# A change to a kernel

A Trainium2 kernel in Tile. Each change is traced through the code before it is run; then its result is given, and at the end why.

## The inputs

From the reference program:

~~~python
kernel_name = 'mk_xattn_ffn_d2_seqx_r4_b32a1e'
~~~

The reference program's inputs, by name, type and shape:

~~~text
x: float32 [32, 128, 256]
ctx_1024: float32 [32, 128, 256]
mask_BxSxS2_ik1: int32 [32, 128, 128]
L0_ffn_w_gate: float32 [768, 256]
L0_ffn_w_up: float32 [768, 256]
L0_ffn_w_down: float32 [256, 768]
L1_xattn_Wq: float32 [256, 1024]
L1_xattn_bq: float32 [1024]
L1_xattn_Wk: float32 [256, 1024]
L1_xattn_bk: float32 [1024]
L1_xattn_Wv: float32 [256, 1024]
L1_xattn_bv: float32 [1024]
L1_xattn_Wo: float32 [1024, 256]
L1_xattn_bo: float32 [256]
L1_xattn_ln_gamma: float32 [256]
L1_xattn_ln_beta: float32 [256]
L1_ffn_W1: float32 [8, 256, 1024]
L1_ffn_b1: float32 [8, 1024]
L1_ffn_W2: float32 [8, 1024, 256]
L1_ffn_b2: float32 [8, 256]
L1_ffn_Wr: float32 [256, 8]
L1_ffn_br: float32 [8]
~~~

## The kernel

This version passes the check below.

~~~python
from contextlib import ExitStack
import concourse.bass as bass
import concourse.tile as tile
from concourse import bass_isa, mybir
from concourse.masks import make_identity
from concourse._compat import with_exitstack
F32 = mybir.dt.float32
I32 = mybir.dt.int32
U32 = mybir.dt.uint32
I16 = mybir.dt.int16
U16 = mybir.dt.uint16
AF = mybir.ActivationFunctionType
ALU = mybir.AluOpType
AX = mybir.AxisListType
PSUM = bass.MemoryType.PSUM
DRAM = bass.MemoryType.DRAM
P = 128
EPS = 1e-5
QMAX = 32767.0
TINY = 1e-12
TWO16 = 65536.0
def bc(ap, axis, n):
    u = ap.unsqueeze(axis)
    shape = list(u.shape)
    shape[axis] = n
    return u.to_broadcast(shape)
@with_exitstack
def tile_xattn_ffn_d2(
    ctx: ExitStack,
    tc: tile.TileContext,
    x,
    cx,
    mask,
    w_gate,
    w_up,
    w_down,
    wq,
    bq,
    wk,
    bk,
    wv,
    bv,
    wo,
    bo,
    gamma,
    beta,
    w1b,
    w2,
    b2,
    wr,
    br,
    out,
):
    nc = tc.nc
    B, S, D = x.shape
    KD = D // P
    H0 = 16
    HD0 = D // H0
    I0 = w_gate.shape[0]
    M0 = I0 // P
    HD1 = 64
    D1 = H0 * HD1
    M1 = D1 // P
    E = b2.shape[0]
    FF = 1024
    MF = FF // P
    NB = (B * S - E) // P + E
    dram = ctx.enter_context(tc.tile_pool(name="dram", bufs=1, space=DRAM))
    x1_d = dram.tile([B, P, D], F32, name="x1_d")
    x2_d = dram.tile([B, P, D], F32, name="x2_d")
    xn_d = dram.tile([B * P, D], F32, name="xn_d")
    ys_d = dram.tile([NB * P, D], F32, name="ys_d")
    const = ctx.enter_context(tc.tile_pool(name="const", bufs=1, side="left"))
    small = ctx.enter_context(tc.tile_pool(name="small", bufs=4, side="left"))
    ident = const.tile([P, P], F32, name="ident")
    make_identity(nc, ident)
    neghalf = const.tile([P, 4], F32, name="neghalf")
    nc.gpsimd.memset(neghalf, -0.5)
    kacc = const.tile([E, D], F32, name="kacc")
    def ln_stats(tiles, n, tag):
        mv = small.tile([P, n, 2], F32, tag=f"mv{tag}", name=f"mv{tag}")
        for i, t in enumerate(tiles):
            st = small.tile([P, 6], F32, tag=f"st{tag}", name=f"st{tag}")
            nc.vector.bn_stats(st, t)
            nc.vector.bn_aggr(mv[:, i, :], st)
        ve = small.tile([P, n], F32, tag=f"ve{tag}", name=f"ve{tag}")
        nc.vector.tensor_scalar_add(ve, mv[:, :, 1], EPS)
        rstd = small.tile([P, n], F32, tag=f"rs{tag}", name=f"rs{tag}")
        nc.gpsimd.tensor_tensor(rstd, ve, neghalf[:, :n], ALU.pow)
        return mv, rstd
    def ln_apply(dst, src, mv, rstd, i):
        nc.vector.tensor_scalar(
            dst, src, mv[:, i, 0:1], rstd[:, i : i + 1], ALU.subtract, ALU.mult
        )
    def global_absmax(parts, name):
        m = const.tile([P, 1], F32, name=f"m_{name}")
        nc.vector.tensor_reduce(m, parts, AX.X, ALU.max)
        g = const.tile([P, 1], F32, name=f"g_{name}")
        nc.gpsimd.partition_all_reduce(g, m, P, bass_isa.ReduceOp.max)
        return g
    def scale_of(g, factor, name):
        s = const.tile([P, 1], F32, name=f"s_{name}")
        nc.vector.tensor_scalar(s, g, factor / QMAX, TINY, ALU.mult, ALU.max)
        i = const.tile([P, 1], F32, name=f"i_{name}")
        nc.vector.reciprocal(i, s)
        return s, i
    xqp = tc.tile_pool(name="xqp", bufs=1, side="right")
    xqT = xqp.__enter__().tile([P, KD, B * P], F32, name="xqT")
    wpool = tc.tile_pool(name="w0", bufs=1, side="left")
    wp = wpool.__enter__()
    wuT = wp.tile([P, KD, I0], F32, name="wuT")
    wgT = wp.tile([P, KD, I0], F32, name="wgT")
    wdT = wp.tile([P, M0, D], F32, name="wdT")
    with (
        tc.tile_pool(name="xn1p", bufs=1, side="left") as xnp,
        tc.tile_pool(name="aload", bufs=2, side="left") as ld,
        tc.tile_pool(name="awork", bufs=2, side="left") as wk_,
        tc.tile_pool(name="a_sc", bufs=2, space=PSUM) as psc,
        tc.tile_pool(name="a_pt", bufs=2, space=PSUM) as ppt,
        tc.tile_pool(name="a_o", bufs=1, space=PSUM) as po,
        tc.tile_pool(name="a_tr", bufs=1, space=PSUM) as ptr,
    ):
        xn1 = xnp.tile([P, B, D], F32, name="xn1")
        amax_x = xnp.tile([P, B], F32, name="amax_x")
        hpc = P // HD0
        bmask = xnp.tile([P, hpc], F32, name="bmask")
        nc.gpsimd.memset(bmask, HD0**-0.5)
        nc.gpsimd.affine_select(
            out=bmask, in_=bmask, pattern=[[-HD0, hpc]], compare_op=ALU.is_ge,
            fill=0.0, base=0, channel_multiplier=1,
        )
        nc.gpsimd.affine_select(
            out=bmask, in_=bmask, pattern=[[HD0, hpc]], compare_op=ALU.is_ge,
            fill=0.0, base=HD0 - 1, channel_multiplier=-1,
        )
        other = xnp.tile([P, E, E], F32, name="other")
        nc.gpsimd.memset(other, 1.0)
        nc.gpsimd.affine_select(
            out=other, in_=other, pattern=[[1, E], [-1, E]], compare_op=ALU.not_equal,
            fill=0.0, base=0, channel_multiplier=0,
        )
        ones8 = xnp.tile([E, E], F32, name="ones8")
        nc.gpsimd.memset(ones8, 1.0)
        groups = B // 4
        def load(g):
            xg = ld.tile([P, 4, D], F32, tag="xg", name="xg")
            nc.sync.dma_start(out=xg, in_=x[4 * g : 4 * g + 4].rearrange("b s d -> s b d"))
            cg = ld.tile([P, 4, D], F32, tag="cg", name="cg")
            nc.sync.dma_start(out=cg, in_=cx[4 * g : 4 * g + 4].rearrange("b s d -> s b d"))
            mg = ld.tile([P, 4, P], I32, tag="mg", name="mg")
            nc.sync.dma_start(out=mg, in_=mask[4 * g : 4 * g + 4].rearrange("b q k -> q b k"))
            return xg, cg, mg
        first = load(0)
        def lpbq(w, dst, name):
            no, ni = w.shape
            a, nb = no // P, ni // 32
            wt = ld.tile([P, a, ni], F32, tag="wt", name=f"wt_{name}")
            nc.scalar.dma_start(out=wt, in_=w.rearrange("(a p) i -> p a i", p=P))
            flat = wt.rearrange("p a (n k) -> p (a n) k", k=32)
            sc = small.tile([P, a * nb], F32, tag="wsc", name=f"wsc_{name}")
            nc.vector.tensor_reduce(sc, flat, AX.X, ALU.max, apply_absolute_value=True)
            nc.vector.tensor_scalar(sc, sc, 1.0 / 7.0, TINY, ALU.mult, ALU.max)
            inv = small.tile([P, a * nb], F32, tag="winv", name=f"winv_{name}")
            nc.vector.reciprocal(inv, sc)
            wi = ld.tile([P, a * nb, 32], I16, tag="wi", name=f"wi_{name}")
            nc.vector.tensor_tensor(wi, flat, bc(inv, 2, 32), ALU.mult)
            nc.vector.tensor_scalar(wi, wi, 7.0, -8.0, ALU.min, ALU.max)
            nc.vector.tensor_tensor(flat, wi, bc(sc, 2, 32), ALU.mult)
            for k in range(ni // P):
                for a0 in range(0, a, 4):
                    n = min(4, a - a0)
                    ps = ppt.tile([P, 4, P], F32, tag="pt", name="ps_w")
                    for i in range(n):
                        nc.tensor.transpose(
                            ps[:, i, :], wt[:, a0 + i, k * P : (k + 1) * P], ident
                        )
                    nc.scalar.copy(
                        dst[:, k, a0 * P : (a0 + n) * P],
                        ps[:, :n, :].rearrange("p i o -> p (i o)"),
                    )
        lpbq(w_up, wuT, "u")
        lpbq(w_gate, wgT, "g")
        lpbq(w_down, wdT, "d")
        b2s = xnp.tile([E, D], F32, name="b2s")
        nc.scalar.dma_start(out=b2s, in_=b2)
        rb1 = xnp.tile([P, E, MF], F32, name="rb1")
        nc.scalar.dma_start(
            out=rb1, in_=w1b.rearrange("(e p) f -> p e f", p=P)[:, :, KD * FF :]
        )
        nc.vector.tensor_scalar_max(rb1, rb1, 0.0)
        ps_k = po.tile([P, 512], F32, tag="o", name="ps_b2")
        nc.tensor.matmul(ps_k[:E, :D], lhsT=ones8, rhs=b2s, start=True, stop=True)
        nc.vector.tensor_copy(kacc, ps_k[:E, :D])
        def unrouted(e):
            w2e = ld.tile([P, MF, D], F32, tag="w2e", name="w2e", bufs=1)
            nc.scalar.dma_start(
                out=w2e, in_=w2[e * P : (e + 1) * P, :].rearrange("p (c d) -> p c d", d=D)
            )
            lt = wk_.tile([P, MF, E], F32, tag="lt", name="lt")
            nc.vector.tensor_tensor(
                lt, bc(rb1[:, e, :], 2, E), bc(other[:, e, :], 1, MF), ALU.mult
            )
            ps = ptr.tile([P, 512], F32, tag="tr", name="ps_r")
            for c in range(MF):
                nc.tensor.matmul(
                    ps[:E, :D], lhsT=lt[:, c, :], rhs=w2e[:, c, :],
                    start=(c == 0), stop=(c == MF - 1),
                )
            nc.vector.tensor_tensor(kacc, ps[:E, :D], kacc, ALU.add)
        loaded = {0: first}
        def pre(b):
            g, i = divmod(b, 4)
            if i == 0:
                xg, cg, mg = loaded.pop(g)
                if g + 1 < groups:
                    loaded[g + 1] = load(g + 1)
                mneg = wk_.tile([P, 4, P], F32, tag="mneg", name="mneg")
                nc.gpsimd.tensor_scalar_mul(mneg, mg, -10000.0)
                mv, rstd = ln_stats([xg[:, n, :] for n in range(4)], 4, "a")
                grp.update(xg=xg, cg=cg, mneg=mneg, mv=mv, rstd=rstd)
            xg, cg = grp["xg"], grp["cg"]
            xn = wk_.tile([P, D], F32, tag="xn", name="xn")
            ln_apply(xn, xg[:, i, :], grp["mv"], grp["rstd"], i)
            tr = ptr.tile([P, 4, P], F32, tag="tr", name="tr")
            for k in range(KD):
                nc.tensor.transpose(tr[:, k, :], xn[:, k * P : (k + 1) * P], ident)
                nc.tensor.transpose(tr[:, 2 + k, :], cg[:, i, k * P : (k + 1) * P], ident)
            qkT = wk_.tile([P, 4, P], F32, tag="qkT", name="qkT")
            nc.vector.tensor_copy(qkT, tr)
            kblk = wk_.tile([P, KD, hpc, P], F32, tag="kblk", name="kblk")
            for k in range(KD):
                nc.gpsimd.tensor_tensor(
                    kblk[:, k], bc(qkT[:, 2 + k, :], 1, hpc), bc(bmask, 2, P), ALU.mult
                )
            sums = small.tile([P, H0], F32, tag="sums", name="sums")
            return dict(
                x=xg[:, i, :], c=cg[:, i, :], mneg=grp["mneg"][:, i, :], qkT=qkT, kblk=kblk,
                sums=sums, pr={},
            )
        def scores(s, k):
            sc_ps = psc.tile([P, hpc, P], F32, tag="sc", name="sc_ps")
            for j in range(0, hpc, 4):
                nc.tensor.matmul(
                    sc_ps[:, j : j + 4, :], lhsT=s["qkT"][:, k, :],
                    rhs=s["kblk"][:, k, j : j + 4, :], start=True, stop=True,
                )
            sc = wk_.tile([P, hpc, P], F32, tag="sc", name="sc")
            nc.vector.tensor_tensor(sc, sc_ps, bc(s["mneg"], 1, hpc), ALU.add)
            nmax = small.tile([P, hpc], F32, tag="nmax", name="nmax")
            nc.vector.tensor_reduce(nmax, sc, AX.X, ALU.max, negate=True)
            pr = wk_.tile([P, hpc, P], F32, tag="pr", name="pr")
            for h in range(hpc):
                hh = k * hpc + h
                nc.scalar.activation(
                    pr[:, h, :], sc[:, h, :], AF.Exp, bias=nmax[:, h : h + 1],
                    accum_out=s["sums"][:, hh : hh + 1],
                )
            s["pr"][k] = pr
        def values(s, k):
            pr = s["pr"].pop(k)
            prT = wk_.tile([P, hpc, P], F32, tag="prT", name="prT")
            for j in range(0, hpc, 4):
                pt = ppt.tile([P, 4, P], F32, tag="pt", name="pt")
                for h in range(4):
                    nc.tensor.transpose(pt[:, h, :], pr[:, j + h, :], ident)
                if j == 0:
                    nc.scalar.copy(prT[:, j : j + 4, :], pt)
                else:
                    nc.vector.tensor_copy(prT[:, j : j + 4, :], pt)
            if k == 0:
                s["o"] = po.tile([P, 512], F32, tag="o", name="o_ps")
            for h in range(hpc):
                cols = slice((k * hpc + h) * HD0, (k * hpc + h + 1) * HD0)
                nc.tensor.matmul(
                    s["o"][:, cols], lhsT=prT[:, h, :], rhs=s["c"][:, cols],
                    start=True, stop=True,
                )
        def finish(s, b):
            rsum = small.tile([P, H0], F32, tag="rsum", name="rsum")
            nc.vector.reciprocal(rsum, s["sums"])
            x1 = wk_.tile([P, D], F32, tag="x1", name="x1")
            nc.vector.tensor_tensor(
                x1.rearrange("p (h d) -> p h d", d=HD0),
                s["o"][:, :D].rearrange("p (h d) -> p h d", d=HD0),
                bc(rsum, 2, HD0), ALU.mult,
            )
            nc.gpsimd.tensor_tensor(x1, x1, s["x"], ALU.add)
            nc.sync.dma_start(out=x1_d[b], in_=x1)
            mv1, rstd1 = ln_stats([x1], 1, "b")
            ln_apply(xn1[:, b, :], x1, mv1, rstd1, 0)
            nc.vector.tensor_reduce(
                amax_x[:, b : b + 1], xn1[:, b, :], AX.X, ALU.max,
                apply_absolute_value=True,
            )
        grp = {}
        states = {0: pre(0)}
        scores(states[0], 0)
        for b in range(B):
            for k in range(KD):
                if k == 0 and b + 1 < B:
                    states[b + 1] = pre(b + 1)
                nb, nk = divmod(b * KD + k + 1, KD)
                if nb < B:
                    scores(states[nb], nk)
                values(states[b], k)
            finish(states.pop(b), b)
            if b % 4 == 3 and b // 4 < E:
                unrouted(b // 4)
        s_x, i_x = scale_of(global_absmax(amax_x, "x"), 1.0, "x")
        for b in range(B):
            q16 = wk_.tile([P, D], I16, tag="q16", name="q16")
            nc.vector.tensor_scalar_mul(q16, xn1[:, b, :], i_x)
            xq = wk_.tile([P, D], F32, tag="xq", name="xq")
            nc.scalar.activation(xq, q16, AF.Copy, scale=s_x)
            pt = ppt.tile([P, 4, P], F32, tag="pt", name="pt_x")
            for k in range(KD):
                nc.tensor.transpose(pt[:, k, :], xq[:, k * P : (k + 1) * P], ident)
            nc.vector.tensor_copy(xqT[:, :, b * P : (b + 1) * P], pt[:, :KD, :])
    TB = 512
    NT = B * P // TB
    with (
        tc.tile_pool(name="u16p", bufs=1, side="left") as up,
        tc.tile_pool(name="r1p", bufs=NT, side="left") as rp,
        tc.tile_pool(name="b_mm", bufs=4, space=PSUM) as pmm,
        tc.tile_pool(name="b_dn", bufs=3, space=PSUM) as pdn,
    ):
        HM = M0 // 2
        amax = {
            n: up.tile([P, NT, 2], F32, name=f"amax_{n}") for n in ("u", "g", "s", "o")
        }
        def absmax(n, t, r):
            for i in range(2):
                nc.vector.tensor_reduce(
                    amax[n][:, t, i : i + 1], r[:, i * HM : (i + 1) * HM, :], AX.XY,
                    ALU.max, apply_absolute_value=True,
                )
        def project(wT, n):
            tiles = []
            for t in range(NT):
                r = rp.tile([P, M0, TB], F32, tag="r1", name="r1")
                for m in range(M0):
                    ps = pmm.tile([P, TB], F32, tag="mm", name="ps_mm")
                    for k in range(KD):
                        nc.tensor.matmul(
                            ps, lhsT=wT[:, k, m * P : (m + 1) * P],
                            rhs=xqT[:, k, t * TB : (t + 1) * TB],
                            start=(k == 0), stop=(k == KD - 1),
                        )
                    nc.scalar.copy(r[:, m, :], ps)
                absmax(n, t, r)
                tiles.append(r)
            return tiles
        def flat(a):
            return a.rearrange("p t i -> p (t i)")
        ups = project(wuT, "u")
        s_u, i_u = scale_of(global_absmax(flat(amax["u"]), "u"), 1.0, "u")
        u16 = []
        for t in range(NT):
            u = up.tile([P, M0, TB], I16, tag=f"u16_{t}", name=f"u16_{t}")
            nc.vector.tensor_scalar_mul(u, ups[t], i_u)
            u16.append(u)
        gates = project(wgT, "g")
        xqp.__exit__(None, None, None)
        s_g, i_g = scale_of(global_absmax(flat(amax["g"]), "g"), 1.0, "g")
        with tc.tile_pool(name="bel", bufs=2, side="right") as el:
            for t in range(NT):
                for i in range(2):
                    r = gates[t][:, i * HM : (i + 1) * HM, :]
                    g16 = el.tile([P, HM, TB], I16, tag="g16", name="g16")
                    nc.vector.tensor_scalar_mul(g16, r, i_g)
                    sig = el.tile([P, HM, TB], F32, tag="sig", name="sig")
                    nc.scalar.activation(sig, g16, AF.Sigmoid, scale=s_g)
                    s16 = el.tile([P, HM, TB], U16, tag="s16", name="s16")
                    nc.vector.tensor_scalar_mul(s16, sig, TWO16)
                    nc.vector.scalar_tensor_tensor(r, g16, s_g, s16, ALU.mult, ALU.mult)
                absmax("s", t, gates[t])
            s_s, i_s = scale_of(global_absmax(flat(amax["s"]), "s"), 1.0 / TWO16, "s")
            k_s = const.tile([P, 1], F32, name="k_s")
            nc.vector.tensor_scalar_mul(k_s, i_s, 1.0 / TWO16)
            for t in range(NT):
                for i in range(2):
                    r = gates[t][:, i * HM : (i + 1) * HM, :]
                    g16 = el.tile([P, HM, TB], I16, tag="g16", name="gs16")
                    nc.vector.tensor_scalar_mul(g16, r, k_s)
                    nc.vector.scalar_tensor_tensor(
                        r, g16, s_s, u16[t][:, i * HM : (i + 1) * HM, :], ALU.mult, ALU.mult
                    )
                absmax("o", t, gates[t])
        g_o = const.tile([P, 1], F32, name="g_ou")
        nc.vector.tensor_tensor(
            g_o, global_absmax(flat(amax["o"]), "o"), s_u, ALU.mult
        )
        s_o, i_o = scale_of(g_o, 1.0, "o")
        k_o = const.tile([P, 1], F32, name="k_o")
        nc.vector.tensor_tensor(k_o, i_o, s_u, ALU.mult)
        with tc.tile_pool(name="bdn", bufs=2, side="right") as dn:
            for t in range(NT):
                for i in range(2):
                    cols = slice(i * 256, (i + 1) * 256)
                    b0 = t * 4 + i * 2
                    x1 = dn.tile([P, 2, D], F32, tag="x1", name="x1r")
                    nc.sync.dma_start(out=x1, in_=x1_d[b0 : b0 + 2].rearrange("b s d -> s b d"))
                    o16 = dn.tile([P, M0, 256], I16, tag="o16", name="o16")
                    nc.vector.tensor_scalar_mul(o16, gates[t][:, :, cols], k_o)
                    oq = dn.tile([P, M0, 256], F32, tag="oq", name="oq")
                    nc.scalar.activation(oq, o16, AF.Copy, scale=s_o)
                    x2 = dn.tile([P, 2, D], F32, tag="x2", name="x2")
                    ps = pdn.tile([P, 2, D], F32, tag="dn", name="ps_dn")
                    for j in range(2):
                        for m in range(M0):
                            nc.tensor.matmul(
                                ps[:, j, :], lhsT=oq[:, m, j * P : (j + 1) * P],
                                rhs=wdT[:, m, :], start=(m == 0), stop=(m == M0 - 1),
                            )
                    nc.vector.tensor_tensor(x2, ps, x1, ALU.add)
                    nc.sync.dma_start(out=x2_d[b0 : b0 + 2].rearrange("b s d -> s b d"), in_=x2)
    wpool.__exit__(None, None, None)
    res = ctx.enter_context(tc.tile_pool(name="res", bufs=1, side="left"))
    x3 = res.tile([P, B, D], F32, name="x3")
    onehot = res.tile([P, B, E], F32, name="onehot")
    iota_i = res.tile([P, P], I32, name="iota_i")
    nc.gpsimd.iota(iota_i, pattern=[[1, P]], base=0, channel_multiplier=0)
    iota = res.tile([P, P], F32, name="iota")
    nc.vector.tensor_copy(iota, iota_i)
    with (
        tc.tile_pool(name="cw", bufs=1, side="left") as cw,
        tc.tile_pool(name="cqkv", bufs=2, side="left") as qkv,
        tc.tile_pool(name="cld", bufs=2, side="left") as ld,
        tc.tile_pool(name="cwork", bufs=2, side="left") as wk_,
        tc.tile_pool(name="c_mm", bufs=2, space=PSUM) as pmm,
        tc.tile_pool(name="c_sc", bufs=1, space=PSUM) as psc,
        tc.tile_pool(name="c_pt", bufs=2, space=PSUM) as ppt,
        tc.tile_pool(name="c_o", bufs=2, space=PSUM) as po,
    ):
        wq_s = cw.tile([P, KD, D1], F32, name="wq_s")
        wk_s = cw.tile([P, KD, D1], F32, name="wk_s")
        wv_s = cw.tile([P, KD, D1], F32, name="wv_s")
        for t_, w_ in ((wq_s, wq), (wk_s, wk), (wv_s, wv)):
            nc.scalar.dma_start(out=t_, in_=w_.rearrange("(k p) n -> p k n", p=P))
        wo_s = cw.tile([P, M1, D], F32, name="wo_s")
        nc.scalar.dma_start(out=wo_s, in_=wo.rearrange("(m p) d -> p m d", p=P))
        wr_s = cw.tile([P, KD, E], F32, name="wr_s")
        nc.scalar.dma_start(out=wr_s, in_=wr.rearrange("(k p) e -> p k e", p=P))
        bqk = cw.tile([P, 2, M1], F32, name="bqk")
        with nc.allow_non_contiguous_dma(reason="biases by partition, 4 KB each"):
            nc.scalar.dma_start(out=bqk[:, 0, :], in_=bq.rearrange("(m p) -> p m", p=P))
            nc.scalar.dma_start(out=bqk[:, 1, :], in_=bk.rearrange("(m p) -> p m", p=P))
        rows = {}
        for n, v in (("bv", bv), ("bo", bo), ("gamma", gamma), ("beta", beta), ("br", br)):
            rows[n] = cw.tile([P, v.shape[0]], F32, name=f"row_{n}")
            nc.scalar.dma_start(out=rows[n], in_=v.partition_broadcast(P))
        G = 2
        TG = G * P
        def load_c(g):
            b0 = g * G
            x2 = ld.tile([P, G, D], F32, tag="x2", name="x2c")
            nc.sync.dma_start(out=x2, in_=x2_d[b0 : b0 + G].rearrange("b s d -> s b d"))
            cg = ld.tile([P, G, D], F32, tag="cg", name="cgc")
            nc.sync.dma_start(out=cg, in_=cx[b0 : b0 + G].rearrange("b s d -> s b d"))
            return x2, cg
        def project_c(g, x2, cg, s):
            r = wk_.tile([P, G, D], F32, tag="r", name="r")
            mv, rstd = ln_stats([x2[:, i, :] for i in range(G)], G, "c")
            for i in range(G):
                ln_apply(r[:, i, :], x2[:, i, :], mv, rstd, i)
            rb = wk_.tile([P, G, D], F32, tag="rb", name="rb")
            nc.gpsimd.tensor_tensor(rb, r, bc(rows["bo"], 1, G), ALU.add)
            rT = wk_.tile([P, KD, TG], F32, tag="rT", name="rT")
            cT = wk_.tile([P, KD, TG], F32, tag="cT", name="cT")
            qT = qkv.tile([P, M1, TG], F32, tag="qT", name="qT")
            kT = qkv.tile([P, M1, TG], F32, tag="kT", name="kT")
            v = qkv.tile([P, G, D1], F32, tag="v", name="v")
            s.update(x2=x2, rb=rb, qT=qT, kT=kT, v=v)
            for src, dst in ((cg, cT), (r, rT)):
                pt = pmm.tile([P, KD, TG], F32, tag="mm", name="pt_c")
                for k in range(KD):
                    for i in range(G):
                        nc.tensor.transpose(
                            pt[:, k, i * P : (i + 1) * P],
                            src[:, i, k * P : (k + 1) * P], ident,
                        )
                nc.vector.tensor_copy(dst, pt)
            yield
            for m in range(M1):
                ps = pmm.tile([P, 2, TG], F32, tag="mm", name="ps_qk")
                for j, (w_, src) in enumerate(((wk_s, cT), (wq_s, rT))):
                    for k in range(KD):
                        nc.tensor.matmul(
                            ps[:, j, :], lhsT=w_[:, k, m * P : (m + 1) * P],
                            rhs=src[:, k, :], start=(k == 0), stop=(k == KD - 1),
                        )
                nc.scalar.activation(
                    kT[:, m, :], ps[:, 0, :], AF.Identity, bias=bqk[:, 1, m : m + 1]
                )
                nc.vector.tensor_scalar(
                    qT[:, m, :], ps[:, 1, :], bqk[:, 0, m : m + 1], HD1**-0.5,
                    ALU.add, ALU.mult,
                )
                yield
            for i in range(G):
                for n in range(0, D1, 512):
                    ps = pmm.tile([P, 512], F32, tag="mm", name="ps_v")
                    for k in range(KD):
                        nc.tensor.matmul(
                            ps, lhsT=cT[:, k, i * P : (i + 1) * P],
                            rhs=wv_s[:, k, n : n + 512],
                            start=(k == 0), stop=(k == KD - 1),
                        )
                    nc.vector.tensor_tensor(
                        v[:, i, n : n + 512], ps, rows["bv"][:, n : n + 512], ALU.add
                    )
                    yield
        def scores_c(s, i, hf, u):
            tok = slice(i * P, (i + 1) * P)
            pr = wk_.tile([P, 8, P], F32, tag="pr", name="pr_c")
            sums = small.tile([P, 8], F32, tag="sumsc", name="sumsc")
            u.update(pr=pr, sums=sums)
            scs = [psc.tile([P, 4, P], F32, tag=f"sc{p}", name=f"sc_c{p}") for p in range(2)]
            for mm in range(4):
                m = hf * 4 + mm
                for par in range(2):
                    half = slice(par * HD1, (par + 1) * HD1)
                    nc.tensor.matmul(
                        scs[par][:, mm, :], lhsT=s["qT"][half, m, tok],
                        rhs=s["kT"][half, m, tok], start=True, stop=True,
                    )
            for par in range(2):
                nmax = small.tile([P, 4], F32, tag="nmaxc", name="nmaxc")
                nc.vector.tensor_reduce(nmax, scs[par], AX.X, ALU.max, negate=True)
                for mm in range(4):
                    h = 2 * mm + par
                    nc.scalar.activation(
                        pr[:, h, :], scs[par][:, mm, :], AF.Exp, bias=nmax[:, mm : mm + 1],
                        accum_out=sums[:, h : h + 1],
                    )
        def transpose_c(u):
            rsum = small.tile([P, 8], F32, tag="rsumc", name="rsumc")
            nc.vector.reciprocal(rsum, u["sums"])
            prT = wk_.tile([P, 8, P], F32, tag="prT", name="prT_c")
            u.update(prT=prT)
            pr = u["pr"]
            for j, eng in ((0, nc.vector), (4, nc.gpsimd)):
                eng.tensor_tensor(
                    pr[:, j : j + 4, :], pr[:, j : j + 4, :], bc(rsum[:, j : j + 4], 2, P),
                    ALU.mult,
                )
            for j in range(0, 8, 4):
                pt = ppt.tile([P, 4, P], F32, tag="pt", name="pt_p")
                for h in range(4):
                    nc.tensor.transpose(pt[:, h, :], pr[:, j + h, :], ident)
                if j == 0:
                    nc.scalar.copy(prT[:, j : j + 4, :], pt)
                else:
                    nc.vector.tensor_copy(prT[:, j : j + 4, :], pt)
        def values_c(s, i, hf, u, oT):
            o_ps = po.tile([P, 4, P], F32, tag="o", name="o_c")
            for mm in range(4):
                for par in range(2):
                    c0 = (hf * 8 + 2 * mm + par) * HD1
                    nc.tensor.matmul(
                        o_ps[par * HD1 : (par + 1) * HD1, mm, :],
                        lhsT=s["v"][:, i, c0 : c0 + HD1], rhs=u["prT"][:, 2 * mm + par, :],
                        start=True, stop=True,
                    )
            nc.scalar.copy(oT[:, hf * 4 : hf * 4 + 4, :], o_ps)
        def finish_c(s, b, oT):
            i = b % G
            y_ps = po.tile([P, 512], F32, tag="o", name="y_ps")
            for m in range(M1):
                nc.tensor.matmul(
                    y_ps[:, :D], lhsT=oT[:, m, :], rhs=wo_s[:, m, :],
                    start=(m == 0), stop=(m == M1 - 1),
                )
            y = wk_.tile([P, D], F32, tag="y", name="y")
            nc.vector.tensor_tensor(y, y_ps[:, :D], s["rb"][:, i, :], ALU.add)
            mv1, rstd1 = ln_stats([y], 1, "d")
            ln_apply(y, y, mv1, rstd1, 0)
            nc.gpsimd.tensor_tensor(y, y, rows["gamma"], ALU.mult)
            nc.gpsimd.tensor_tensor(y, y, rows["beta"], ALU.add)
            nc.gpsimd.tensor_tensor(x3[:, b, :], y, s["x2"][:, i, :], ALU.add)
            xn = wk_.tile([P, D], F32, tag="xn", name="xn_c")
            mv2, rstd2 = ln_stats([x3[:, b, :]], 1, "e")
            ln_apply(xn, x3[:, b, :], mv2, rstd2, 0)
            nc.sync.dma_start(out=xn_d[b * P : (b + 1) * P, :], in_=xn)
            return xn
        def route(b, xn):
            pt = ppt.tile([P, 4, P], F32, tag="pt", name="pt_n")
            for k in range(KD):
                nc.tensor.transpose(pt[:, k, :], xn[:, k * P : (k + 1) * P], ident)
            xnT = wk_.tile([P, KD, P], F32, tag="xnT", name="xnT")
            nc.scalar.copy(xnT, pt[:, :KD, :])
            l_ps = po.tile([P, 512], F32, tag="o", name="l_ps")
            for k in range(KD):
                nc.tensor.matmul(
                    l_ps[:, :E], lhsT=xnT[:, k, :], rhs=wr_s[:, k, :],
                    start=(k == 0), stop=(k == KD - 1),
                )
            lg = small.tile([P, E], F32, tag="lg", name="lg")
            nc.vector.tensor_tensor(lg, l_ps[:, :E], rows["br"], ALU.add)
            top = small.tile([P, 8], F32, tag="top", name="top")
            nc.vector.max(top, lg)
            idx = small.tile([P, 8], U32, tag="idx", name="idx")
            nc.vector.max_index(idx, top, lg)
            idf = small.tile([P, 1], F32, tag="idf", name="idf")
            nc.vector.tensor_copy(idf, idx[:, 0:1])
            nc.vector.tensor_scalar(onehot[:, b, :], iota[:, :E], idf, None, ALU.is_equal)
        NG = B // G
        N = B * 2
        per = (4, 3, 3, 3)
        groups_ = {0: {}}
        for _ in project_c(0, *load_c(0), groups_[0]):
            pass
        ahead = load_c(1)
        units = {0: {}}
        scores_c(groups_[0], 0, 0, units[0])
        oTs, late, steps = {}, {}, iter(())
        for n in range(N):
            b, hf = divmod(n, 2)
            g, i = divmod(b, G)
            if i == 0 and hf == 0 and g + 1 < NG:
                groups_[g + 1] = {}
                steps = project_c(g + 1, *ahead, groups_[g + 1])
                if g + 2 < NG:
                    ahead = load_c(g + 2)
            if hf == 0:
                oTs[b] = wk_.tile([P, M1, P], F32, tag="oT", name="oT")
            transpose_c(units[n])
            if n + 1 < N:
                nb, nhf = divmod(n + 1, 2)
                units[n + 1] = {}
                scores_c(groups_[nb // G], nb % G, nhf, units[n + 1])
            for _ in range(per[2 * i + hf]):
                next(steps, None)
            values_c(groups_[g], i, hf, units.pop(n), oTs[b])
            if n > 0:
                pb, phf = divmod(n - 1, 2)
                if phf == 1:
                    late[pb] = finish_c(groups_[pb // G], pb, oTs.pop(pb))
                elif pb > 0:
                    route(pb - 1, late.pop(pb - 1))
        late[B - 1] = finish_c(groups_[NG - 1], B - 1, oTs.pop(B - 1))
        for b in sorted(late):
            route(b, late[b])
    with (
        tc.tile_pool(name="dr", bufs=1, side="left") as dr,
        tc.tile_pool(name="dw", bufs=2, side="left") as dw,
        tc.tile_pool(name="dwork", bufs=3, side="left") as wk_,
    ):
        slot_i = dr.tile([P, B], I32, name="slot_i")
        tok_i = dr.tile([P, NB], I32, name="tok_i")
        wrow_i = dr.tile([P, NB], I32, name="wrow_i")
        sel = dr.tile([E, NB, P], F32, name="sel")
        with (
            tc.tile_pool(name="rt", bufs=1, side="right") as rt,
            tc.tile_pool(name="rtw", bufs=4, side="right") as rtw,
            tc.tile_pool(name="d_rt", bufs=1, space=PSUM) as prt,
        ):
            ones = rt.tile([P, P], F32, name="ones")
            nc.gpsimd.memset(ones, 1.0)
            below = rt.tile([P, P], F32, name="below")
            nc.gpsimd.affine_select(
                out=below, in_=ones, pattern=[[1, P]], compare_op=ALU.is_gt,
                fill=0.0, base=0, channel_multiplier=-1,
            )
            oh = onehot.rearrange("p b e -> p (b e)")
            cnt_ps = prt.tile([P, B, E], F32, name="cnt_ps")
            nc.tensor.matmul(
                cnt_ps.rearrange("p b e -> p (b e)"), lhsT=ones, rhs=oh, start=True, stop=True
            )
            pre_ps = prt.tile([P, B, E], F32, name="pre_ps")
            nc.tensor.matmul(
                pre_ps.rearrange("p b e -> p (b e)"), lhsT=below, rhs=oh, start=True, stop=True
            )
            cnt = rt.tile([P, E, B], F32, name="cnt")
            nc.vector.tensor_copy(cnt, cnt_ps.rearrange("p b e -> p e b"))
            zero = rt.tile([P, B], F32, name="zero")
            nc.gpsimd.memset(zero, 0.0)
            cum = rt.tile([P, E, B], F32, name="cum")
            for e in range(E):
                nc.vector.tensor_tensor_scan(
                    cum[:, e, :], cnt[:, e, :], zero, 0.0, ALU.add, ALU.add
                )
            nblk = rt.tile([P, E], I32, name="nblk")
            nc.vector.tensor_scalar(
                nblk, cum[:, :, B - 1], 63.5, 1.0 / P, ALU.add, ALU.mult
            )
            nblk_f = rt.tile([P, E], F32, name="nblk_f")
            nc.vector.tensor_copy(nblk_f, nblk)
            endb = rt.tile([P, E], F32, name="endb")
            nc.vector.tensor_tensor_scan(endb, nblk_f, zero[:, :E], 0.0, ALU.add, ALU.add)
            base = rt.tile([P, E], F32, name="base")
            nc.vector.tensor_tensor(base, endb, nblk_f, ALU.subtract)
            nc.vector.tensor_scalar_mul(base, base, float(P))
            off = rt.tile([P, E, B], F32, name="off")
            nc.vector.tensor_tensor(off, cum, cnt, ALU.subtract)
            nc.vector.tensor_tensor(off, off, bc(base, 2, B), ALU.add)
            pos = rt.tile([P, B, E], F32, name="pos")
            nc.vector.tensor_tensor(
                pos, pre_ps, off.rearrange("p e b -> p b e"), ALU.add
            )
            nc.vector.tensor_tensor(pos, pos, onehot, ALU.mult)
            slot = rt.tile([P, B], F32, name="slot")
            nc.vector.tensor_reduce(slot, pos, AX.X, ALU.add)
            nc.vector.tensor_copy(slot_i, slot)
            sd_i = rt.tile([P, B], I32, name="sd_i")
            nc.vector.tensor_single_scalar(sd_i, slot_i, 7, ALU.arith_shift_right)
            sd = rt.tile([P, B], F32, name="sd")
            nc.vector.tensor_copy(sd, sd_i)
            sm_i = rt.tile([P, B], I32, name="sm_i")
            nc.vector.tensor_single_scalar(sm_i, slot_i, P - 1, ALU.bitwise_and)
            sm = rt.tile([P, B], F32, name="sm")
            nc.vector.tensor_copy(sm, sm_i)
            tid_i = rt.tile([P, B], I32, name="tid_i")
            nc.gpsimd.iota(tid_i, pattern=[[P, B]], base=0, channel_multiplier=1)
            tid = rt.tile([P, B], F32, name="tid")
            nc.vector.tensor_copy(tid, tid_i)
            tok_ps = prt.tile([P, NB], F32, name="tok_ps")
            for b in range(B):
                at = rtw.tile([P, P], F32, tag="at", name="at")
                nc.vector.tensor_scalar(at, iota, sm[:, b : b + 1], None, ALU.is_equal)
                ids = rtw.tile([P, NB], F32, tag="ids", name="ids")
                nc.vector.tensor_scalar(
                    ids, iota[:, :NB], sd[:, b : b + 1], tid[:, b : b + 1],
                    ALU.is_equal, ALU.mult,
                )
                nc.tensor.matmul(tok_ps, lhsT=at, rhs=ids, start=(b == 0), stop=(b == B - 1))
            nc.vector.tensor_copy(tok_i, tok_ps)
            ge = rt.tile([P, NB, E], F32, name="ge")
            nc.vector.tensor_tensor(
                ge, bc(iota[:, :NB], 2, E), bc(endb, 1, NB), ALU.is_ge
            )
            eb = rt.tile([P, NB], F32, name="eb")
            nc.vector.tensor_reduce(eb, ge, AX.X, ALU.add)
            nc.vector.tensor_scalar_min(eb, eb, float(E - 1))
            pid_i = rt.tile([P, 1], I32, name="pid_i")
            nc.gpsimd.iota(pid_i, pattern=[[0, 1]], base=0, channel_multiplier=1)
            pid = rt.tile([P, 1], F32, name="pid")
            nc.vector.tensor_copy(pid, pid_i)
            nc.vector.tensor_scalar(wrow_i, eb, float(P), pid, ALU.mult, ALU.add)
            nc.vector.tensor_scalar(
                sel, bc(eb[:E, :], 2, P), pid[:E, :], None, ALU.is_equal
            )
        def gather(dst, table, idx):
            nc.gpsimd.indirect_dma_start(
                out=dst, out_offset=None, in_=table,
                in_offset=bass.IndirectOffsetOnAxis(ap=idx, axis=0),
            )
        with (
            tc.tile_pool(name="d_tr", bufs=1, space=PSUM) as ptr,
            tc.tile_pool(name="d_h", bufs=2, space=PSUM) as ph,
            tc.tile_pool(name="d_y", bufs=2, space=PSUM) as py,
        ):
            W1N = w1b.shape[1]
            for j in range(NB):
                xb = wk_.tile([P, D], F32, tag="xb", name="xb")
                gather(xb, xn_d, tok_i[:, j : j + 1])
                w1t = dw.tile([P, W1N], F32, tag="w1t", name="w1t")
                gather(w1t, w1b, wrow_i[:, j : j + 1])
                w2t = dw.tile([P, MF, D], F32, tag="w2t", name="w2t")
                gather(w2t.rearrange("p c d -> p (c d)"), w2, wrow_i[:, j : j + 1])
                tr = ptr.tile([P, KD, P], F32, tag="tr", name="tr_d")
                for k in range(KD):
                    nc.tensor.transpose(tr[:, k, :], xb[:, k * P : (k + 1) * P], ident)
                xbT = wk_.tile([P, KD, P], F32, tag="xbT", name="xbT")
                nc.vector.tensor_copy(xbT, tr)
                hT = wk_.tile([P, MF, P], F32, tag="hT", name="hT")
                for q in range(2):
                    h_ps = ph.tile([P, 4, P], F32, tag="h", name="h_ps")
                    for c4 in range(4):
                        c = q * 4 + c4
                        for k in range(KD):
                            nc.tensor.matmul(
                                h_ps[:, c4, :],
                                lhsT=w1t[:, k * FF + c * P : k * FF + (c + 1) * P],
                                rhs=xbT[:, k, :], start=(k == 0), stop=(k == KD - 1),
                            )
                    for c4 in range(4):
                        c = q * 4 + c4
                        b1c = w1t[:, KD * FF + c : KD * FF + c + 1]
                        if q == 0:
                            nc.scalar.activation(
                                hT[:, c, :], h_ps[:, c4, :], AF.Relu, bias=b1c
                            )
                        else:
                            nc.vector.tensor_scalar(
                                hT[:, c, :], h_ps[:, c4, :], b1c, 0.0, ALU.add, ALU.max
                            )
                y_ps = py.tile([P, 512], F32, tag="y", name="y_d")
                for c in range(MF):
                    nc.tensor.matmul(
                        y_ps[:, :D], lhsT=hT[:, c, :], rhs=w2t[:, c, :],
                        start=(c == 0), stop=False,
                    )
                nc.tensor.matmul(
                    y_ps[:, :D], lhsT=sel[:, j, :], rhs=kacc, start=False, stop=True
                )
                yb = wk_.tile([P, D], F32, tag="yb", name="yb")
                nc.vector.tensor_copy(yb, y_ps[:, :D])
                nc.sync.dma_start(out=ys_d[j * P : (j + 1) * P, :], in_=yb)
        for b in range(B):
            yt = wk_.tile([P, D], F32, tag="yt", name="yt", bufs=6)
            gather(yt, ys_d, slot_i[:, b : b + 1])
            nc.vector.tensor_tensor(yt, yt, x3[:, b, :], ALU.add)
            nc.sync.dma_start(out=out[b], in_=yt)
_INS = [
    "x", "ctx_1024", "mask_BxSxS2_ik1",
    "L0_ffn_w_gate", "L0_ffn_w_up", "L0_ffn_w_down",
    "L1_xattn_Wq", "L1_xattn_bq", "L1_xattn_Wk", "L1_xattn_bk",
    "L1_xattn_Wv", "L1_xattn_bv", "L1_xattn_Wo", "L1_xattn_bo",
    "L1_xattn_ln_gamma", "L1_xattn_ln_beta",
    "W1b1", "W2", "L1_ffn_b2", "L1_ffn_Wr", "L1_ffn_br",
]
def _arrays(inputs):
    import numpy as np
    a = {k: np.ascontiguousarray(v) for k, v in inputs.items()}
    w1, b1, w2 = a.pop("L1_ffn_W1"), a.pop("L1_ffn_b1"), a.pop("L1_ffn_W2")
    e, d, h = w1.shape
    a["W1b1"] = np.concatenate(
        [
            w1.reshape(e, d // P, P, h).transpose(0, 2, 1, 3).reshape(e * P, d // P * h),
            b1.reshape(e, h // P, P).transpose(0, 2, 1).reshape(e * P, h // P),
        ],
        axis=1,
    )
    a["W2"] = np.ascontiguousarray(
        w2.reshape(e, h // P, P, d).transpose(0, 2, 1, 3).reshape(e * P, h // P * d)
    )
    return a
def kernel(**inputs):
    import concourse.bacc as _bacc
    from concourse.bass_utils import run_bass_kernel_spmd as _run
    nc = _bacc.Bacc("TRN2", target_bir_lowering=False, num_devices=1)
    given = _arrays(inputs)
    arrays, args = {}, []
    for name in _INS:
        a = given[name]
        arrays[f"in_{name}_dram"] = a
        args.append(
            nc.dram_tensor(
                f"in_{name}_dram", a.shape, mybir.dt.from_np(a.dtype), kind="ExternalInput"
            ).ap()
        )
    shape = given["x"].shape
    args.append(nc.dram_tensor("out_0_dram", shape, F32, kind="ExternalOutput").ap())
    with tile.TileContext(nc) as tc:
        tile_xattn_ffn_d2(tc, *args)
    r = _run(nc, [arrays], core_ids=[0])
    return r.results[0]["out_0_dram"]
~~~

## The check

Each version is built for the chip and then run in the instruction-level simulator with its race detector on. The run must end, and the outputs must be finite and agree with the reference within bounds. A version can fail by a data race, a semaphore race, a deadlock, NaN or inf, wrong values, a read of memory that it has not written, or a refusal by the build. The simulator fills memory that was never written with NaN and refuses most reads of bytes that still belong to an earlier tile. Tile gives a tile its slot at its first write; tiles of one tag take their slots in the order in which the code first writes them, while other ready work may be reordered; a deadlock over slots is found when the kernel is built. The race detector takes semaphore waits and drains, with what follows from them, as order. Queue order serves between TensorE's matmuls and transposes, except in the row-tile case below; on another engine it does not order a compute instruction's write after an earlier compute instruction's read, whatever the distance. It also counts as data races, when nothing orders them, two engines on one PSUM bank and 32-partition quadrant, reads included; two matmuls from different row tiles of one tiling mode into one bank and quadrant; and two Pool instructions in which different Q7 cores both read or both write the same 16 partitions, the cores being counted from each operand's start partition. A wait on an engine's compute instruction covers its earlier compute instructions. Most reads of SBUF or PSUM bytes last written under another tensor's name are refused, padding included.

## Change 1, to the kernel above

~~~diff
--- before.py
+++ after.py
@@ -425,7 +425,7 @@
     with (
         tc.tile_pool(name="cw", bufs=1, side="left") as cw,
         tc.tile_pool(name="cqkv", bufs=2, side="left") as qkv,
-        tc.tile_pool(name="cld", bufs=2, side="left") as ld,
+        tc.tile_pool(name="cld", bufs=3, side="left") as ld,
         tc.tile_pool(name="cwork", bufs=2, side="left") as wk_,
         tc.tile_pool(name="c_mm", bufs=2, space=PSUM) as pmm,
         tc.tile_pool(name="c_sc", bufs=1, space=PSUM) as psc,
@@ -533,17 +533,19 @@
                         pr[:, h, :], scs[par][:, mm, :], AF.Exp, bias=nmax[:, mm : mm + 1],
                         accum_out=sums[:, h : h + 1],
                     )
-        def transpose_c(u):
+        def normal_c(u):
             rsum = small.tile([P, 8], F32, tag="rsumc", name="rsumc")
             nc.vector.reciprocal(rsum, u["sums"])
-            prT = wk_.tile([P, 8, P], F32, tag="prT", name="prT_c")
-            u.update(prT=prT)
             pr = u["pr"]
             for j, eng in ((0, nc.vector), (4, nc.gpsimd)):
                 eng.tensor_tensor(
                     pr[:, j : j + 4, :], pr[:, j : j + 4, :], bc(rsum[:, j : j + 4], 2, P),
                     ALU.mult,
                 )
+        def transpose_c(u):
+            pr = u["pr"]
+            prT = wk_.tile([P, 8, P], F32, tag="prT", name="prT_c")
+            u.update(prT=prT)
             for j in range(0, 8, 4):
                 pt = ppt.tile([P, 4, P], F32, tag="pt", name="pt_p")
                 for h in range(4):
@@ -606,41 +608,48 @@
             nc.vector.tensor_scalar(onehot[:, b, :], iota[:, :E], idf, None, ALU.is_equal)
         NG = B // G
         N = B * 2
-        per = (4, 3, 3, 3)
+        fill = ((1, 1, 2), (1, 1, 1), (1, 1, 1), (1, 1, 1))
         groups_ = {0: {}}
-        for _ in project_c(0, *load_c(0), groups_[0]):
-            pass
-        ahead = load_c(1)
-        units = {0: {}}
-        scores_c(groups_[0], 0, 0, units[0])
-        oTs, late, steps = {}, {}, iter(())
-        for n in range(N):
-            b, hf = divmod(n, 2)
-            g, i = divmod(b, G)
-            if i == 0 and hf == 0 and g + 1 < NG:
-                groups_[g + 1] = {}
-                steps = project_c(g + 1, *ahead, groups_[g + 1])
-                if g + 2 < NG:
-                    ahead = load_c(g + 2)
-            if hf == 0:
-                oTs[b] = wk_.tile([P, M1, P], F32, tag="oT", name="oT")
-            transpose_c(units[n])
-            if n + 1 < N:
-                nb, nhf = divmod(n + 1, 2)
-                units[n + 1] = {}
-                scores_c(groups_[nb // G], nb % G, nhf, units[n + 1])
-            for _ in range(per[2 * i + hf]):
-                next(steps, None)
-            values_c(groups_[g], i, hf, units.pop(n), oTs[b])
-            if n > 0:
-                pb, phf = divmod(n - 1, 2)
-                if phf == 1:
-                    late[pb] = finish_c(groups_[pb // G], pb, oTs.pop(pb))
-                elif pb > 0:
-                    route(pb - 1, late.pop(pb - 1))
-        late[B - 1] = finish_c(groups_[NG - 1], B - 1, oTs.pop(B - 1))
-        for b in sorted(late):
-            route(b, late[b])
+        with tc.manual_schedule(engines={mybir.EngineType.PE}):
+            for _ in project_c(0, *load_c(0), groups_[0]):
+                pass
+            ahead = load_c(1)
+            units = {0: {}}
+            scores_c(groups_[0], 0, 0, units[0])
+            oTs, late, steps = {}, {}, iter(())
+            for n in range(N):
+                b, hf = divmod(n, 2)
+                g, i = divmod(b, G)
+                f = fill[2 * i + hf]
+                if i == 0 and hf == 0 and g + 1 < NG:
+                    groups_[g + 1] = {}
+                    steps = project_c(g + 1, *ahead, groups_[g + 1])
+                    if g + 2 < NG:
+                        ahead = load_c(g + 2)
+                if hf == 0:
+                    oTs[b] = wk_.tile([P, M1, P], F32, tag="oT", name="oT")
+                if n + 1 < N:
+                    nb, nhf = divmod(n + 1, 2)
+                    units[n + 1] = {}
+                    scores_c(groups_[nb // G], nb % G, nhf, units[n + 1])
+                normal_c(units[n])
+                for _ in range(f[0]):
+                    next(steps, None)
+                transpose_c(units[n])
+                for _ in range(f[1]):
+                    next(steps, None)
+                values_c(groups_[g], i, hf, units.pop(n), oTs[b])
+                for _ in range(f[2]):
+                    next(steps, None)
+                if n > 0:
+                    pb, phf = divmod(n - 1, 2)
+                    if phf == 1:
+                        late[pb] = finish_c(groups_[pb // G], pb, oTs.pop(pb))
+                    elif pb > 0:
+                        route(pb - 1, late.pop(pb - 1))
+            late[B - 1] = finish_c(groups_[NG - 1], B - 1, oTs.pop(B - 1))
+            for b in sorted(late):
+                route(b, late[b])
     with (
         tc.tile_pool(name="dr", bufs=1, side="left") as dr,
         tc.tile_pool(name="dw", bufs=2, side="left") as dw,
~~~

### Trace

1. Hunks in diff order.
 - Pool `cld` goes from `bufs=2` to `bufs=3` (tags `x2`, `cg`).
 - `transpose_c` is split. `normal_c` holds the reciprocal and the in-place scaling of `pr`. `transpose_c` holds `prT`, the PE transposes and the copies.
 - `per` becomes `fill`, three counts per unit.
 - The whole phase C driver moves under `tc.manual_schedule(engines={mybir.EngineType.PE})`. `scores_c(n+1)` now precedes `normal_c(n)` and `transpose_c(n)`, and generator steps stand before the transposes, before `values_c` and after it.

2. Shapes. `tr` has slots k and 2+k, so KD=2 and D=256; G=2, TG=256, M1=8, D1=1024. `unrouted(b // 4)` covers all experts, and with E=8 (`ones8`) B is at least 32. Taking B=32 gives N=64 and NG=16.

3. Space. One `cld` slot is 2\*256\*4 = 2048 bytes per tag, so growth is 4 KiB. Phase C is about: `cw` 39 KiB, `cqkv` 48, `cld` 12, `cwork` 46, `res` 34, plus a few KiB of `const` and `small`. That is near 185 KiB, against about 208 usable as the Trainium skill's SBUF page has it. PSUM is unchanged: `c_mm` 2, `sc0` and `sc1` 1 each, `c_pt` 2, `c_o` 2, which makes 8 banks.

4. Generator count. `project_c` yields once after its transposes, 8 times in the m loop and 4 times for `v`, 13 in all. `fill` sums to 4+3+3+3 = 13, so each group's work is finished before `steps` is replaced.

5. Are `qT` and `kT` of the next group written before they are read? At n=4g+3, `scores_c` is called for unit 4g+4 of group g+1, ahead of that trip's three steps. By then 4+3+3 = 10 steps have run: 1 transpose step, 8 q/k steps and 1 `v` step. All eight m blocks exist. The last three `v` pieces come from `f = (1, 1, 1)` in that trip, while `values_c(groups_[g+1])` first runs at n=4g+4. Group 0 is fully drained by the opening `for`.

6. New names. `normal_c` reads `u["sums"]` and `u["pr"]`, both set by `scores_c` one trip before. `transpose_c` sets `u["prT"]`, which `values_c` reads before its `units.pop(n)` result goes away. For n=0, `units[0]` was filled before the loop. For n=63 the `n + 1 < N` branch is skipped, and unit 63's scores came at n=62.

7. Manual order on PE takes away the freedom to run later PE work early. Question: does some PE instruction need a slot that only a later PE instruction frees? Start with `sc0`/`sc1`, one slot each. Scores(n+1) need the eight exps of unit n to have read. Those exps write `pr(n)`, whose slot comes from `pr(n-2)`, freed by the transposes in trip n-2. `pr(n+1)` needs `pr(n-1)`, whose transposes are in trip n-1, before scores(n+1). No exp of unit n or n+1 needs normal(n). This chain points backward only.

8. `sums` has 4 slots; `sums(n+1)` needs `sums(n-3)`, read by that unit's reciprocal. `nmaxc` has 4 slots with two used per unit, freed by the exps. Neither waits on later PE work.

9. `pt`: each transpose group is copied to `prT(n)`, whose slot frees with values(n-2). `pt_n` is copied to `xnT`, read by the router matmuls directly after. Tag `o`: `o_c` goes to `oT(b)`, first written in trip 2b; `oT(b-2)` is freed by `finish_c(b-2)` in trip 2b-2. `y_ps` drains to `y`, and `l_ps` to `lg`.

10. `x2`. In trip 4g, `load_c(g+2)` is called, and its tile feeds the PE transposes of `r` at the first step of trip 4g+4. `finish_c(2g+1)`, the last reader of `x2(g)`, stands after that step in trip 4g+4. With two slots, `x2(g+2)` would need `x2(g)`, and a forced PE order would close a cycle. With three slots it takes that of `x2(g-1)`, last read by `finish_c(2g-1)` in trip 4g. First case: `x2(3)`, called at n=4 and needed at n=8, takes the slot of `x2(0)`, read by `finish_c(1)` at n=4. Last: `x2(15)` is called at n=52 and frees through `finish_c(25)` at n=52, needed at n=56. `bufs=3` closes exactly this one.

11. `cg(g+2)` takes the slot of `cg(g-1)`, whose transposes are long past.

12. `rb` keeps two slots. `rb(g+2)` is written by `nc.gpsimd.tensor_tensor(rb, r, ...)` in the first step of trip 4g+4 and needs `rb(g)`, last read by `finish_c(2g+1)` later in that trip. Does PE work between them need `rb(g+2)`? The PE transposes take `cg` and `r`, and q/k/v take `rT`, `cT`; `rb(g+2)` is read first in `finish_c(2g+4)`. So PE passes on to `y_ps`. Could the Pool add sit at the head of the Pool queue and block? Pool is not in `engines`, so ready work such as the Pool half of `normal_c` can be placed before the add that lacks a slot. `normal_c(4g+4)` is also traced before that step. The PE route to `y_ps` in trip 4g+4 runs through the transposes of unit 4g+4, values and q/k evacuations, none fed by that Pool add. VectorE reads `rb(g)` and the slot frees.

13. `r(g+2)` needs `r(g)`, read by its transposes and by `rb(g)`'s write, which took place at trip 4g-4 or after `finish_c(2g-3)` there. `rT(g+2)` and `cT(g+2)` need group g's, used up in trip 4g-1. `kT(g+2)`/`qT(g+2)` start in trip 4g+4, after group g's last scores in trip 4g+2. `v(g+2)` starts in trip 4g+6, after values in trip 4g+3.

14. `mm` has two banks. Each `pt_c`, `ps_qk` and `ps_v` is evacuated by an ACT or DVE instruction writing the tiles of step 13. `xn_c(b)` needs `xn_c(b-2)`, routed at n=2b-1, before `finish_c(b)` at n=2b+2. `y(b)` needs `y(b-2)`, whose last reader is a Pool add into `x3` that reads loaded `x2`.

15. Races. The row tiles (`half` at 0 and 64) still write separate banks, `sc0` and `sc1`. `values_c` uses column tiles with K=128. Pool operands all start at partition 0. In-place scaling of `pr` still precedes the transposes that read it, and the tile dependencies are untouched. The manual block fixes order, not waits; how it is implemented is not in the printed lines.

16. Numerics. Same operations and operands per unit; only the issue order differs. The route sequence is unchanged: n=63 routes 30, then `finish_c(31)` and `route(31)`.

17. Weighing. The serious risk is a slot cycle under the fixed PE order. `x2` would be it and is closed by `bufs=3`; `rb` is the riskiest remaining reuse, closed by the fact that PE never reads `rb` and that only PE is fixed. The forecast is that it builds and passes.

Verdict before the run: it passes the check (chance of passing: 83 in 100).

### Result

The version passed the check.

## Why change 1 passed

A near version deadlocked:

~~~text
DeadlockException: Deadlock detected!
Tile x2c_5388 (needed by I-5389, InstDMACopy from kernel.py::457) is waiting for a slot of tag 'x2' of pool 'cld' (bufs=2); all of that tag's slots are held by x2c_5251, x2c_5360.
Tile cgc_6590 (needed by I-6591, InstDMACopy from kernel.py::459) is waiting for a slot of tag 'cg' of pool 'cld' (bufs=2); all of that tag's slots are held by cgc_5756, cgc_6173.
If the tiles on a line above must be live at the same time, raise bufs= for their tag or give some of them another tag.
  line 854, in kernel: with tile.TileContext(nc) as tc:
~~~

From that version to this one:

~~~diff
--- before.py
+++ after.py
@@ -426,5 +426,5 @@
         tc.tile_pool(name="cw", bufs=1, side="left") as cw,
         tc.tile_pool(name="cqkv", bufs=2, side="left") as qkv,
-        tc.tile_pool(name="cld", bufs=2, side="left") as ld,
+        tc.tile_pool(name="cld", bufs=3, side="left") as ld,
         tc.tile_pool(name="cwork", bufs=2, side="left") as wk_,
         tc.tile_pool(name="c_mm", bufs=2, space=PSUM) as pmm,
~~~

The place most likely to break is `x2`. `load_c(g+2)` is called in trip 4g. Its tile feeds the PE transposes of `r` in the first generator step of trip 4g+4. `finish_c(2g+1)`, the last reader of `x2(g)` through `s["x2"][:, i, :]`, stands later in that trip. `tc.manual_schedule(engines={mybir.EngineType.PE})` fixes that order on PE.

With two slots, `x2(g+2)` waits for `x2(g)`. That tile waits for the `y_ps` matmuls, which stand behind transposes that need `x2(g+2)`. The near version's message fits this: `x2c_5388` waits while `x2c_5251` and `x2c_5360` hold the slots, likely groups 2, 0 and 1. The `cg` line is likely a consequence: `cgc_5756` and `cgc_6173` are loaded ahead for transposes that PE never reaches.

`tc.tile_pool(name="cld", bufs=3, side="left")` gives `x2(g+2)` the slot of `x2(g-1)`, last read by `finish_c(2g-1)` in trip 4g. The kernel before the change had two slots and no manual order, so PE work of `finish_c` could be placed before the transposes.

The deciding rule, that a cycle over slots is found at build, comes from the check's text and the message. The cycle itself comes from the code.

On a chip. No chip run of this version is shown, and a pass in the simulator leaves that open.

The trace in hindsight. The forecast was right. Step 10 decided it: it found the two-slot cycle between the first step of trip 4g+4 and `finish_c(2g+1)`, and named `bufs=3` as what removes it. The near version's deadlock on tag `x2` confirms this. Recounted and matching: 13 yields against 4+3+3+3, `x2(3)` freed at n=4, `x2(15)` freed at n=52, and first `v` piece in trip 4g+6. The pass settles the doubt of step 12 over `rb` with two slots, which rested partly on a guess about how Pool work is placed. It also shows no race under the manual block of step 15, whose workings stay unprinted.

To carry over. When an engine's order is fixed by hand, take each tile loaded ahead and compare where its first use on that engine stands against the last reader of the tile whose slot it takes. If the first use comes earlier and that reader depends on later work of the same engine, the pool needs another slot or the engine another order.
